# A change to a kernel

A Trainium2 kernel in raw Bass. Each change is traced through the code before it is run; then its result is given, and at the end why.

## The inputs

From the reference program:

~~~python
kernel_name = 'mk_conv_attn_hybrid_d2_conv_nchw128_r2_43427f'
~~~

The reference program's inputs, by name, type and shape:

~~~text
x: float32 [16, 64, 32, 32]
L0_conv_w_i2s: float32 [128, 64]
L0_conv_w_left: float32 [128, 32, 2]
L0_conv_b_left: float32 [128]
L0_conv_w_right: float32 [128, 32, 2]
L0_conv_b_right: float32 [128]
L0_conv_w_skip: float32 [64, 32]
L0_conv_b_skip: float32 [64]
L1_attn_W_in: float32 [64, 256]
L1_attn_W_delta: float32 [128, 128]
L1_attn_W_B: float32 [128, 128]
L1_attn_W_C: float32 [128, 128]
L1_attn_W_out: float32 [128, 64]
L1_attn_A: float32 [128, 128]
L1_attn_D: float32 [128]
L1_ffn_gate_w: float32 [32, 64]
L1_ffn_gate_b: float32 [32]
L1_ffn_weight1: float32 [32, 65, 256]
L1_ffn_weight2: float32 [32, 257, 64]
~~~

## The kernel

This version passes the check below. Parts that the changes do not touch are left out, as marked.

~~~python
from contextlib import ExitStack
import concourse.bass as bass
from concourse import mybir
F32 = mybir.dt.float32
BF16 = mybir.dt.bfloat16
ALU = mybir.AluOpType
ACT = mybir.ActivationFunctionType
AX = mybir.AxisListType
BATCH = 16
CH = 64
SIDE = 32
LEN = SIDE * SIDE
FEAT = CH // 2
STEPS = SIDE
INNER = 128
STATE = 128
EXPERTS = 32
TOPK = 8
HIDDEN = 256
BANK = 512
DMA = 16
START = 8
GROUP = 4
# ... lines 24 to 30 left out
CHUNKS = LEN // BANK
# ... lines 32 to 39 left out
def conv_phase(nc, x_pad, w_left, w_right, bias_left, bias_right, w_skip_left, w_skip_right, b_skip, x1_dram):
    with ExitStack() as ctx:
        def sb(name, shape, dt=F32):
            return ctx.enter_context(nc.sbuf_tensor(name, shape, dt))
        sem = Semaphores(nc, ctx, "conv")
# ... lines 45 to 56 left out
        pre = [ctx.enter_context(nc.psum_tensor(f"pre{c}", [128, 4, BANK], F32)) for c in range(CHUNKS)]
        weights_in, x_in, zeroed, state_zeroed = sem("weights_in"), sem("x_in"), sem("zeroed"), sem("state_zeroed")
# ... lines 59 to 64 left out
        passed = sem("passed")
# ... lines 66 to 188 left out
        def _(dve):
            dve.wait_ge(zeroed, START + 1)
            dve.wait_ge(weights_in, START + 7 * DMA)
            with dve.Fori(0, ROUNDS) as r:
# ... lines 193 to 212 left out
                def first(t):
# ... lines 214 to 223 left out
                for k in range(SKIPS):
# ... lines 225 to 230 left out
                    dve.scalar_tensor_tensor(
                        out=x1[k % 2][CH:128, :].rearrange("p (h w) -> p h w", w=SIDE),
                        in0=pre[k // 2 % 2][CH:128, k % 2, :].rearrange("p (h w) -> p h w", w=SIDE),
                        scalar=skip_b[CH:128, :],
                        in1=image(rows[h][CH:128, q, :], MARGIN + CIMG * c),
# ... lines 236 to 263 stand in the diff
            return ctx.enter_context(nc.sbuf_tensor(name, shape, dt))
        sem = Semaphores(nc, ctx, "proj")
        win = sb("win", [128, CHUNKS, 2 * INNER])
        wdelta, wb, wc, wmean = (sb("wdelta", [INNER, INNER]), sb("wb", [INNER, STATE]),
                                 sb("wc", [INNER, INNER]), sb("wmean", [128, 128]))
        eps = sb("eps", [128, 1])
# ... lines 270 to 281 stand in the diff
            ps(n) for n in ("mean_ps", "var_ps", "z_ps", "delta_ps", "b_ps", "c_ps"))
# ... lines 283 to 289 stand in the diff
        in_ready, xs_ready, z_ready = sem("in_ready"), sem("xs_ready"), sem("z_ready")
        out_ready, part1_ready, rest1_ready, part2_ready, part3_ready = (
            sem("out_ready"), sem("part1"), sem("rest1"), sem("part2"), sem("part3"))
# ... lines 293 to 299 stand in the diff
            for s in sem.made:
                sp.sem_inc(s, START)
            for d, s in ((wdelta, w_delta), (wb, w_b), (wc, w_c), (wmean, mean_w)):
                sp.dma_start(d[:, :], s).then_inc(weights_in, DMA)
            for c in range(CHUNKS):
                sp.dma_start(win[:, c, :], w_in[c, :, :]).then_inc(weights_in, DMA)
            def load(b, i, turn):
                sp.wait_ge(centred_ready, START + turn * 2)
                for c in range(CHUNKS):
                    sp.dma_start(x[i][CH * c:CH * c + CH, :],
                                 x1_dram[bass.ds(b, 1), :, BANK * c:BANK * c + BANK].rearrange("b c l -> (b c) l")
                                 ).then_inc(x_in[i], DMA)
            def store(b, i, turn):
                for c in range(CHUNKS):
                    n = b * CHUNKS + c
                    for ready, tile, dram in ((z_ready, z, z_dram), (readout_ready, readout, readout_dram),
# ... lines 316 to 339 stand in the diff
                    pe.matmul(xs_ps[c][:, :], win[:, c, 0:INNER], normed[i][:, :], start=True, stop=True)
# ... lines 341 to 412 stand in the diff
FOLD = 4
RING = 4
def scan_phase(nc, delta_dram, input_dram, readout_dram, a_t, selectors, y_dram):
    direct = [k % 4 == 3 for k in range(WIDTH)]
# ... lines 417 to 419 left out
    with ExitStack() as ctx:
        def sb(name, shape, dt=F32):
            return ctx.enter_context(nc.sbuf_tensor(name, shape, dt))
        sem = Semaphores(nc, ctx, "scan")
        states = [sb(f"states{j}", [STATE, WIDTH, BANK]) for j in range(2)]
        spread = sb("spread", [STATE, FOLD * BANK + FOLD])
        readout = sb("s_readout", [STATE, BANK])
        entering = [sb(f"entering{c}", [STATE, BANK]) for c in range(2)]
        parts = sb("s_parts", [128, GROUPS, BANK], BF16)
# ... lines 429 to 435 left out
        delta_ps = [ctx.enter_context(nc.psum_tensor(f"delta_ps{i}", [STATE, BANK], F32)) for i in range(RING)]
        decay = [sb(f"decay{i}", [STATE, BANK]) for i in range(RING)]
        y_ps = [ctx.enter_context(nc.psum_tensor(f"y_ps{h}", [128, BANK], F32)) for h in range(2)]
# ... lines 439 to 460 left out
        HALF = WIDTH // 2
# ... lines 462 to 467 left out
            def load_tokens(p, c):
                sp.dma_start(entering[c][:, :], input_dram[bass.ds(p, 1), :, :].rearrange("n p l -> (n p) l")
                             ).then_inc(entering_in[c], DMA)
# ... lines 471 to 649 left out
def gate_phase(nc, y_dram, z_dram, x1_dram, w_out, mean_w, identity, gate_w, gate_b, x2_dram, normed_dram, logit_dram):
    ROWS = 4 * FOLD
    SPAN = 128 // ROWS
    TILES = INNER * WIDTH * ROWS // 128 // INNER
    with ExitStack() as ctx:
        def sb(name, shape, dt=F32):
            return ctx.enter_context(nc.sbuf_tensor(name, shape, dt))
        def ps(name, rows=128):
            return ctx.enter_context(nc.psum_tensor(name, [rows, BANK], F32))
        sem = Semaphores(nc, ctx, "gate")
        wout, wmean, ident = sb("wout", [INNER, CH]), sb("g_wmean", [128, 128]), sb("g_ident", [128, 128])
        wgate, bgate = sb("wgate", [128, CHUNKS, EXPERTS]), sb("bgate", [CHUNKS * EXPERTS, 1])
        eps = sb("g_eps", [128, 1])
        y = [sb(f"g_y{i}", [128, CHUNKS, TILES, INNER]) for i in range(2)]
        z = [sb(f"g_z{i}", [INNER, CHUNKS, BANK]) for i in range(2)]
# ... lines 665 to 685 stand in the diff
        def _(sp):
            for s in sem.made:
                sp.sem_inc(s, START)
            for d, s in ((wout, w_out), (wmean, mean_w), (ident, identity), (bgate, gate_b)):
                sp.dma_start(d[:, :], s).then_inc(weights_in, DMA)
            sp.dma_start(wgate[:, :, :], gate_w).then_inc(weights_in, DMA)
            def load(b, i, turn):
                if not (isinstance(b, int) and b == 0):
                    sp.wait_ge(x2_ready, START + b - 1)
                sp.dma_start(y[i][:, :, :, :], y_dram[bass.ds(b * CHUNKS + 1, CHUNKS), :, :].rearrange(
                    "n r (s t d) -> (r s) n t d", s=SPAN, d=INNER)).then_inc(loaded[i], DMA)
                sp.dma_start(z[i][:, :, :], z_dram[bass.ds(b * CHUNKS, CHUNKS), :, :].rearrange("n p l -> p n l")
                             ).then_inc(loaded[i], DMA)
                for c in range(CHUNKS):
# ... lines 700 to 715 stand in the diff
            def turn_y(b, i, turn):
                pe.wait_ge(loaded[i], START + (turn + 1) * LOADS * DMA)
                for c in range(CHUNKS):
                    pe.wait_ge(gated_ready, START + b * CHUNKS)
                    for t in range(TILES):
                        mm = pe.transpose(turned_ps[c][:, 128 * t:128 * t + 128], y[i][:, c, t, :], ident[:, :])
                    mm.then_inc(turned, 1)
            def project_out(b, i, turn):
                pe.wait_ge(x2_ready, START + b)
                for c in range(CHUNKS):
                    pe.wait_ge(gated_ready, START + b * CHUNKS + c + 1)
                    pe.sem_inc(passed, 1)
                    mm = pe.matmul(out_ps[CH * c:CH * c + CH, :], wout[:, :], gated[:, c, :], start=True, stop=True)
                mm.then_inc(out_ready, 1)
            def mean(b, i, turn):
                pe.wait_ge(x2_ready, START + b + 1)
                pe.wait_ge(centred_ready, START + b)
                pe.matmul(mean_ps[:, :], wmean[:, :], x2[i][:, :], start=True, stop=True).then_inc(mean_ready, 1)
            def variance(b, i, turn):
                pe.wait_ge(square_ready, START + b + 1)
                pe.wait_ge(std_ready, START + b)
                pe.matmul(var_ps[:, :], wmean[:, :], square[:, :], start=True, stop=True).then_inc(var_ready, 1)
            def score(b, i, turn):
                pe.wait_ge(normed_ready, START + b + 1)
                pe.wait_ge(logits_ready, START + b)
                for c in range(CHUNKS):
# ... lines 742 to 748 stand in the diff
            act.wait_ge(weights_in, START + 5 * DMA)
            def gate_values(b, i, turn):
                act.wait_ge(loaded[i], START + (turn + 1) * LOADS * DMA)
                act.wait_ge(gated_ready, START + b * CHUNKS)
# ... lines 753 to 773 stand in the diff
                dve.wait_ge(swish_ready, START + b + 1)
                dve.wait_ge(out_ready, START + b)
                for c in range(CHUNKS):
                    dve.wait_ge(turned, START + b * CHUNKS + c + 1)
                    order = turned_ps[c][:, :].rearrange("p (t r s) -> p s t r", t=TILES, s=SPAN)
                    dve.tensor_tensor(gated[:, c, :].rearrange("p (s t r) -> p s t r", s=SPAN, t=TILES), order,
                                      swish[:, c, :].rearrange("p (s t r) -> p s t r", s=SPAN, t=TILES),
# ... lines 781 to 802 stand in the diff
        sem = Semaphores(nc, ctx, "expert")
        ident = sb("e_ident", [128, 128])
        w1 = sb("w1", [ROWS1, EXPERTS, HIDDEN])
        w2 = sb("w2", [128, HIDDEN // 128, EXPERTS, CH])
        w2_bias = sb("w2_bias", [1, EXPERTS, CH])
        ones = sb("ones", [1, BATCH])
        logits = [sb(f"e_logits{i}", [128, LEN]) for i in range(2)]
        probs = [sb(f"probs{i}", [128, LEN]) for i in range(2)]
        marked = [sb(f"marked{i}", [128, LEN]) for i in range(2)]
        chosen = [sb(f"chosen{q}", [128, LEN]) for q in range(QUADS)]
# ... lines 813 to 815 left out
        total = sb("total", [128, QUADS])
        share = sb("share", [128, QUADS])
        chosen_t = sb("chosen_t", [128, TILES, 128])
        normed = [sb(f"e_normed{i}", [CH, LEN]) for i in range(2)]
        normed_t = [sb(f"normed_t{i}", [128, TILES, CH]) for i in range(2)]
        pooled = sb("pooled", [ROWS1, BATCH, EXPERTS])
# ... lines 822 to 833 stand in the diff
        normed_in = [sem(f"normed_in{i}") for i in range(2)]
        top_ready, minus_ready, exp_ready, share_ready, probs_ready = (
            sem("top"), sem("minus"), sem("exp"), sem("share"), sem("probs"))
        best_ready, marked_ready, chosen_ready = sem("best"), sem("marked"), sem("chosen")
        chosen_turned, chosen_t_ready, normed_turned, normed_t_ready = (
            sem("chosen_turned"), sem("chosen_t"), sem("normed_turned"), sem("normed_t"))
        pooled_summed, pooled_ready = sem("pooled_summed"), sem("pooled")
# ... lines 841 to 871 stand in the diff
            sp.wait_ge(spread_zeroed, 1)
# ... lines 873 to 893 stand in the diff
                    pe.wait_ge(chosen_t_ready, q)
                for t in range(TILES):
                    mm = pe.transpose(chosen_ps[:, t, :], chosen[q][:, 128 * t:128 * t + 128], ident[:, :])
# ... lines 897 to 908 stand in the diff
                    if b:
                        pe.wait_ge(pooled_ready, b)
                    for t in range(TILES):
                        mm = pe.matmul(pooled_ps[:, 0:EXPERTS], normed_t[b % 2][:, t, :],
                                       chosen_t[:, t, EXPERTS * i:EXPERTS * i + EXPERTS],
                                       start=(t == 0), stop=(t == TILES - 1))
                    mm.then_inc(pooled_summed, 1)
            pe.wait_ge(weights_in, 4 * DMA)
            pe.wait_ge(ones_set, 2)
            pe.wait_ge(pooled_ready, BATCH)
            for e in range(EXPERTS):
                for h in range(2):
                    at = (e % 16 * 2 + h) * BATCH
                    mm = pe.matmul(work_ps[:, e // 16, at:at + BATCH], w1[:, e, 128 * h:128 * h + 128],
                                   pooled[:, :, e], start=True, stop=True)
                if e % 16 == 15:
                    mm.then_inc(hidden_summed, 1)
            for e in range(EXPERTS):
                if e % 16 == 0:
                    pe.wait_ge(hidden_ready, 2)
                out = work_ps[0:BATCH, e // 8, e % 8 * CH:e % 8 * CH + CH]
                for h in range(2):
                    pe.matmul(out, hidden[:, e, h, :], w2[:, h, e, :], start=(h == 0), stop=False)
                mm = pe.matmul(out, ones[:, :], w2_bias[:, e, :], start=False, stop=True)
                if e % 8 == 7:
                    mm.then_inc(results_summed, 1)
# ... lines 935 to 953 stand in the diff
                act.copy(chosen_t[:, 0:4, :], chosen_ps[:, 0:4, :])
                act.copy(chosen_t[:, 4:8, :], chosen_ps[:, 4:8, :]).then_inc(chosen_t_ready, 1)
                for i in range(GROUP):
                    b = q * GROUP + i
# ... lines 958 to 964 stand in the diff
                               work_ps[:, h, :], ACT.Gelu).then_inc(hidden_ready, 1)
        @block.gpsimd
        def _(pool):
            pool.memset(ones[:, :], 1.0).then_inc(ones_set, 1)
            pool.memset(spread[:, :, :, :], 0.0).then_inc(spread_zeroed, 1)
        @block.vector
        def _(dve):
            def top(q):
                dve.wait_ge(logits_in[q % 2], (q // 2 + 1) * DMA)
                dve.max(tops[:, q, :], logits[q % 2][:, :]).then_inc(top_ready, 1)
                dve.wait_ge(top_ready, q + 1)
                dve.tensor_scalar(minus[:, q:q + 1], tops[:, q, 0:1], -1.0, None, ALU.mult).then_inc(minus_ready, 1)
            def choose(q):
                dve.wait_ge(exp_ready, q + 1)
                dve.reciprocal(share[:, q:q + 1], total[:, q:q + 1]).then_inc(share_ready, 1)
                dve.wait_ge(share_ready, q + 1)
                dve.tensor_scalar(probs[q % 2][:, :], probs[q % 2][:, :], share[:, q:q + 1], None,
                                  ALU.mult).then_inc(probs_ready, 1)
                dve.wait_ge(probs_ready, q + 1)
                dve.max(best[:, q, :], probs[q % 2][:, :]).then_inc(best_ready, 1)
                dve.wait_ge(best_ready, q + 1)
                dve.match_replace(out=marked[q % 2][:, :], in_to_replace=best[:, q, :], in_values=probs[q % 2][:, :],
                                  imm_value=-1.0).then_inc(marked_ready, 1)
                dve.wait_ge(marked_ready, q + 1)
                dve.scalar_tensor_tensor(out=chosen[q][:, :], in0=marked[q % 2][:, :], scalar=-1.0,
                                         in1=probs[q % 2][:, :], op0=ALU.is_equal, op1=ALU.mult
# ... lines 991 to 1000 stand in the diff
                    dve.tensor_copy(pooled[0:CH, b, :], pooled_ps[:, 0:EXPERTS]).then_inc(pooled_ready, 1)
            for h in range(4):
# ... lines 1003 to 1015 stand in the diff
    import concourse.bacc as bacc
    from concourse.bass_utils import run_bass_kernel_spmd
    x = np.asarray(inputs["x"])
    f32 = np.float32
    arrays = {"x_pad": np.pad(x, ((0, 0), (0, 0), (0, 0), (0, PITCH - SIDE))).reshape(BATCH, CH, IMG)}
    i2s = np.asarray(inputs["L0_conv_w_i2s"])
# ... lines 1022 to 1056 left out
    readout = scratch("readout_dram", (PAIRS, STATE, BANK))
    z = scratch("z_dram", (PAIRS, INNER, BANK))
    y = scratch("y_dram", (PAIRS + 1, 4 * FOLD, WIDTH * INNER))
    x2 = scratch("x2_dram", (BATCH, CH, LEN))
    normed = scratch("normed_dram", (BATCH, CH, LEN))
    logits = scratch("logit_dram", (BATCH, EXPERTS, LEN))
# ... lines 1063 to 1071 left out
~~~

## The check

Each version is built for the chip and then run in the instruction-level simulator with its race detector on. The run must end, and the outputs must be finite and agree with the reference within bounds. A version can fail by a data race, a semaphore race, a deadlock, NaN or inf, wrong values, a read of memory that it has not written, or a refusal by the build. The simulator fills memory that was never written with NaN and refuses most reads of bytes that still belong to an earlier tile. The race detector takes semaphore waits and drains, with what follows from them, as order. Queue order serves between TensorE's matmuls and transposes, except in the row-tile case below; on another engine it does not order a compute instruction's write after an earlier compute instruction's read, whatever the distance. It also counts as data races, when nothing orders them, two engines on one PSUM bank and 32-partition quadrant, reads included; two matmuls from different row tiles of one tiling mode into one bank and quadrant; and two Pool instructions in which different Q7 cores both read or both write the same 16 partitions, the cores being counted from each operand's start partition. A wait on an engine's compute instruction covers its earlier compute instructions. Most reads of SBUF or PSUM bytes last written under another tensor's name are refused, padding included.

## Change 1, to the kernel above

~~~diff
--- before.py
+++ after.py
@@ -236,28 +236,22 @@
                         op0=ALU.add, op1=ALU.add).then_inc(x1_ready, 1)
 SPLITS = 3
 PAIRS = BATCH * CHUNKS
-def in_pairs(eng, *pieces):
-    def run(early, late, both=(0, 1)):
+def pipelined(eng, *pieces):
+    depth = max(behind for behind, _ in pieces)
+    lead = (depth + 1) // 2 * 2
+    def single_slot(n):
         for behind, piece in pieces:
-            if behind in both:
-                piece(*(late if behind else early))
-    LAST = BATCH // 2 - 1
-    run((0, 0, 0), None, (0,))
-    with eng.Fori(0, LAST) as turn:
-        run((turn * 2 + 1, 1, turn), (turn * 2, 0, turn))
-        run((turn * 2 + 2, 0, turn + 1), (turn * 2 + 1, 1, turn))
-    run((BATCH - 1, 1, LAST), (BATCH - 2, 0, LAST))
-    run(None, (BATCH - 1, 1, LAST), (1,))
-def load_ahead(eng, load, store):
-    LAST = BATCH // 2 - 1
-    for i in range(2):
-        load(i, i, 0)
-    with eng.Fori(0, LAST) as turn:
-        for i in range(2):
-            load(turn * 2 + 2 + i, i, turn + 1)
-            store(turn * 2 + i, i, turn)
-    for i in range(2):
-        store(BATCH - 2 + i, i, LAST)
+            if 0 <= n - behind < BATCH:
+                piece(n - behind, (n - behind) % 2, (n - behind) // 2)
+    for n in range(lead):
+        single_slot(n)
+    with eng.Fori(lead // 2, BATCH // 2) as turn:
+        for parity in range(2):
+            for behind, piece in pieces:
+                i, its_turn = (parity - behind) % 2, turn + (parity - behind) // 2
+                piece(its_turn * 2 + i, i, its_turn)
+    for n in range(BATCH, BATCH + depth):
+        single_slot(n)
 def project_phase(nc, x1_dram, w_in, w_delta, w_b, w_c, mean_w, delta_dram, input_dram, readout_dram, z_dram):
     with ExitStack() as ctx:
         def sb(name, shape, dt=F32):
@@ -270,12 +264,12 @@
         x = [sb(f"px{i}", [128, BANK]) for i in range(2)]
         centred, square, std = sb("centred", [128, BANK]), sb("square", [128, BANK]), sb("std", [128, BANK])
         normed = [sb(f"normed{i}", [128, BANK]) for i in range(2)]
-        xs = [sb(f"xs{c}", [INNER, BANK]) for c in range(2)]
-        z = [sb(f"z{c}", [INNER, BANK]) for c in range(2)]
-        readout = [sb(f"readout{c}", [INNER, BANK]) for c in range(2)]
-        inputs = [sb(f"inputs{c}", [INNER, BANK]) for c in range(2)]
-        parts = [sb(f"parts{c}", [INNER, SPLITS, BANK], BF16) for c in range(2)]
-        rest = [sb(f"rest{c}", [INNER, BANK]) for c in range(2)]
+        xs = [[sb(f"xs{i}{c}", [INNER, BANK]) for c in range(CHUNKS)] for i in range(2)]
+        z = [[sb(f"z{i}{c}", [INNER, BANK]) for c in range(CHUNKS)] for i in range(2)]
+        readout = [[sb(f"readout{i}{c}", [INNER, BANK]) for c in range(CHUNKS)] for i in range(2)]
+        inputs = [[sb(f"inputs{i}{c}", [INNER, BANK]) for c in range(CHUNKS)] for i in range(2)]
+        parts = [[sb(f"parts{i}{c}", [INNER, SPLITS, BANK], BF16) for c in range(CHUNKS)] for i in range(2)]
+        rest = [[sb(f"rest{i}{c}", [INNER, BANK]) for c in range(CHUNKS)] for i in range(2)]
         def ps(name):
             return ctx.enter_context(nc.psum_tensor(name, [128, BANK], F32))
         mean_ps, var_ps, z_ps, delta_ps, b_ps, c_ps = (
@@ -283,7 +277,7 @@
         xs_ps = [ps("xs_ps0"), ps("xs_ps1")]
         weights_in, eps_set = sem("weights_in"), sem("eps_set")
         x_in = [sem(f"x_in{i}") for i in range(2)]
-        stored = [sem(f"stored{c}") for c in range(2)]
+        stored = [sem(f"stored{i}") for i in range(2)]
         mean_ready, centred_ready, square_ready, var_ready, std_ready = (
             sem("mean"), sem("centred"), sem("square"), sem("var"), sem("std"))
         inverse_ready, normed_ready = sem("inverse"), sem("normed")
@@ -293,7 +287,6 @@
         readout_ready, input_ready = sem("readout"), sem("input")
         STORES = 4
         WEIGHTS = 4 + CHUNKS
-        passed = sem("passed")
         block = ctx.enter_context(nc.Block())
         @block.sync
         def _(sp):
@@ -316,24 +309,25 @@
                                               (input_ready, inputs, input_dram)):
                         sp.wait_ge(ready, START + n + 1)
                         sp.dma_start(dram[bass.ds(n, 1), :, :].rearrange("n p l -> (n p) l"),
-                                     tile[c][:, :]).then_inc(stored[c], DMA)
+                                     tile[i][c][:, :]).then_inc(stored[i], DMA)
                     sp.wait_ge(part3_ready, START + n + 1)
                     sp.dma_start(delta_dram[bass.ds(n, 1), :, :, :].rearrange("n s p l -> (n p) s l"),
-                                 parts[c][:, :, :]).then_inc(stored[c], DMA)
-            load_ahead(sp, load, store)
-            for c in range(CHUNKS):
-                sp.wait_ge(stored[c], START + BATCH * STORES * DMA)
+                                 parts[i][c][:, :, :]).then_inc(stored[i], DMA)
+            pipelined(sp, (0, load), (3, store))
+            for i in range(2):
+                sp.wait_ge(stored[i], START + BATCH // 2 * CHUNKS * STORES * DMA)
         @block.tensor
         def _(pe):
             pe.wait_ge(weights_in, START + WEIGHTS * DMA)
-            def norm(b, i, turn):
+            def mean(b, i, turn):
                 pe.wait_ge(x_in[i], START + (turn + 1) * CHUNKS * DMA)
                 pe.wait_ge(centred_ready, START + b)
                 pe.matmul(mean_ps[:, :], wmean[:, :], x[i][:, :], start=True, stop=True).then_inc(mean_ready, 1)
+            def variance(b, i, turn):
                 pe.wait_ge(square_ready, START + b + 1)
                 pe.wait_ge(std_ready, START + b)
                 pe.matmul(var_ps[:, :], wmean[:, :], square[:, :], start=True, stop=True).then_inc(var_ready, 1)
-            def project(b, i, turn):
+            def project_in(b, i, turn):
                 pe.wait_ge(normed_ready, START + b + 1)
                 for c in range(CHUNKS):
                     pe.wait_ge(xs_ready, START + b * CHUNKS)
@@ -341,72 +335,74 @@
                     pe.wait_ge(z_ready, START + b * CHUNKS + c)
                     pe.matmul(z_ps[:, :], win[:, c, INNER:], normed[i][:, :], start=True, stop=True
                               ).then_inc(in_ready, 1)
+            def project_out(b, i, turn):
                 for c in range(CHUNKS):
                     n = b * CHUNKS + c
                     pe.wait_ge(xs_ready, START + n + 1)
                     pe.wait_ge(rest1_ready, START + n)
-                    pe.matmul(delta_ps[:, :], wdelta[:, :], xs[c][:, :], start=True, stop=True)
+                    pe.matmul(delta_ps[:, :], wdelta[:, :], xs[i][c][:, :], start=True, stop=True)
                     pe.wait_ge(input_ready, START + n)
-                    pe.matmul(b_ps[:, :], wb[:, :], xs[c][:, :], start=True, stop=True)
+                    pe.matmul(b_ps[:, :], wb[:, :], xs[i][c][:, :], start=True, stop=True)
                     pe.wait_ge(readout_ready, START + n)
-                    pe.matmul(c_ps[:, :], wc[:, :], xs[c][:, :], start=True, stop=True).then_inc(out_ready, 1)
-            in_pairs(pe, (0, norm), (1, project))
+                    pe.matmul(c_ps[:, :], wc[:, :], xs[i][c][:, :], start=True, stop=True).then_inc(out_ready, 1)
+            pipelined(pe, (1, variance), (2, project_in), (0, mean), (2, project_out))
         @block.scalar
         def _(act):
             act.wait_ge(eps_set, START + 1)
-            def norm(b, i, turn):
+            def deviation(b, i, turn):
                 act.wait_ge(var_ready, START + b + 1)
                 act.wait_ge(normed_ready, START + b)
                 act.activation(std[:, :], var_ps[:, :], ACT.Sqrt, bias=eps[:, :]).then_inc(std_ready, 1)
-            def project(b, i, turn):
+            def move_in(b, i, turn):
                 for c in range(CHUNKS):
                     act.wait_ge(in_ready, START + b * CHUNKS + c + 1)
-                    act.wait_ge(stored[c], START + b * STORES * DMA)
-                    act.wait_ge(input_ready, START + b * CHUNKS)
-                    act.copy(xs[c][:, :], xs_ps[c][:, :]).then_inc(xs_ready, 1)
-                    act.copy(z[c][:, :], z_ps[:, :]).then_inc(z_ready, 1)
+                    act.wait_ge(stored[i], START + turn * CHUNKS * STORES * DMA)
+                    act.wait_ge(input_ready, START + (b - 1) * CHUNKS)
+                    act.copy(xs[i][c][:, :], xs_ps[c][:, :]).then_inc(xs_ready, 1)
+                    act.copy(z[i][c][:, :], z_ps[:, :]).then_inc(z_ready, 1)
+            def move_out(b, i, turn):
                 for c in range(CHUNKS):
                     act.wait_ge(out_ready, START + b * CHUNKS + c + 1)
-                    act.copy(parts[c][:, 0, :], delta_ps[:, :]).then_inc(part1_ready, 1)
-                    act.copy(readout[c][:, :], c_ps[:, :]).then_inc(readout_ready, 1)
-            in_pairs(act, (0, norm), (1, project))
+                    act.copy(parts[i][c][:, 0, :], delta_ps[:, :]).then_inc(part1_ready, 1)
+                    act.copy(readout[i][c][:, :], c_ps[:, :]).then_inc(readout_ready, 1)
+                for c in range(CHUNKS):
+                    act.wait_ge(rest1_ready, START + b * CHUNKS + c + 1)
+                    act.copy(parts[i][c][:, 1, :], rest[i][c][:, :]).then_inc(part2_ready, 1)
+            pipelined(act, (1, deviation), (2, move_in), (2, move_out))
         @block.gpsimd
         def _(pool):
             pool.memset(eps[:, :], 1e-5).then_inc(eps_set, 1)
-            def norm(b, i, turn):
+            def squares(b, i, turn):
                 pool.wait_ge(centred_ready, START + b + 1)
                 pool.wait_ge(var_ready, START + b)
                 pool.tensor_tensor(square[:, :], centred[:, :], centred[:, :], ALU.mult).then_inc(square_ready, 1)
-            def project(b, i, turn):
-                for c in range(CHUNKS):
-                    pool.wait_ge(rest1_ready, START + b * CHUNKS + c + 1)
-                    pool.sem_inc(passed, 1)
-                    pool.tensor_copy(parts[c][:, 1, :], rest[c][:, :]).then_inc(part2_ready, 1)
-            in_pairs(pool, (0, norm), (1, project))
+            pipelined(pool, (0, squares))
         @block.vector
         def _(dve):
-            def norm(b, i, turn):
+            def centre(b, i, turn):
                 dve.wait_ge(mean_ready, START + b + 1)
                 dve.wait_ge(normed_ready, START + b)
                 dve.tensor_tensor(centred[:, :], x[i][:, :], mean_ps[:, :], ALU.subtract).then_inc(centred_ready, 1)
+            def normalise(b, i, turn):
                 dve.wait_ge(std_ready, START + b + 1)
                 dve.reciprocal(std[:, :], std[:, :]).then_inc(inverse_ready, 1)
                 dve.wait_ge(inverse_ready, START + b + 1)
                 dve.tensor_tensor(normed[i][:, :], centred[:, :], std[:, :], ALU.mult).then_inc(normed_ready, 1)
-            def project(b, i, turn):
+            def rest_and_input(b, i, turn):
                 for c in range(CHUNKS):
                     n = b * CHUNKS + c
                     dve.wait_ge(out_ready, START + n + 1)
                     dve.wait_ge(part1_ready, START + n + 1)
-                    dve.wait_ge(stored[c], START + b * STORES * DMA)
-                    dve.tensor_tensor(rest[c][:, :], delta_ps[:, :], parts[c][:, 0, :],
+                    dve.wait_ge(stored[i], START + turn * CHUNKS * STORES * DMA)
+                    dve.tensor_tensor(rest[i][c][:, :], delta_ps[:, :], parts[i][c][:, 0, :],
                                       ALU.subtract).then_inc(rest1_ready, 1)
-                    dve.tensor_tensor(inputs[c][:, :], b_ps[:, :], xs[c][:, :], ALU.mult).then_inc(input_ready, 1)
+                    dve.tensor_tensor(inputs[i][c][:, :], b_ps[:, :], xs[i][c][:, :], ALU.mult).then_inc(input_ready, 1)
+            def third_part(b, i, turn):
                 for c in range(CHUNKS):
                     dve.wait_ge(part2_ready, START + b * CHUNKS + c + 1)
-                    dve.tensor_tensor(parts[c][:, 2, :], rest[c][:, :], parts[c][:, 1, :],
+                    dve.tensor_tensor(parts[i][c][:, 2, :], rest[i][c][:, :], parts[i][c][:, 1, :],
                                       ALU.subtract).then_inc(part3_ready, 1)
-            in_pairs(dve, (0, norm), (1, project))
+            pipelined(dve, (1, normalise), (0, centre), (2, rest_and_input), (2, third_part))
 GROUPS = 4
 WIDTH = INNER // GROUPS
 UNITS = PAIRS * GROUPS * WIDTH
@@ -665,21 +661,24 @@
         x1 = [sb(f"g_x1{i}", [128, BANK]) for i in range(2)]
         swish, gated = sb("swish", [INNER, CHUNKS, BANK]), sb("gated", [INNER, CHUNKS, BANK])
         x2 = [sb(f"g_x2{i}", [128, BANK]) for i in range(2)]
-        centred, square, std = sb("g_centred", [128, BANK]), sb("g_square", [128, BANK]), sb("g_std", [128, BANK])
+        centred = [sb(f"g_centred{i}", [128, BANK]) for i in range(2)]
+        std = [sb(f"g_std{i}", [128, BANK]) for i in range(2)]
+        square = sb("g_square", [128, BANK])
         normed = [sb(f"g_normed{i}", [128, BANK]) for i in range(2)]
         logits = [sb(f"g_logits{i}", [CHUNKS * EXPERTS, BANK]) for i in range(2)]
         turned_ps = [ps(f"turned_ps{c}") for c in range(CHUNKS)]
         out_ps, mean_ps, var_ps, logit_ps = ps("out_ps"), ps("g_mean_ps"), ps("g_var_ps"), ps("logit_ps")
         weights_in, eps_set = sem("weights_in"), sem("eps_set")
         loaded = [sem(f"loaded{i}") for i in range(2)]
-        stored = [sem(f"stored{i}") for i in range(2)]
+        x2_stored = [sem(f"x2_stored{i}") for i in range(2)]
+        scores_stored = [sem(f"scores_stored{i}") for i in range(2)]
         turned, swish_ready, gated_ready, out_ready, x2_ready = (
             sem("turned"), sem("swish"), sem("gated"), sem("out"), sem("x2"))
         mean_ready, centred_ready, square_ready, var_ready, std_ready = (
             sem("mean"), sem("centred"), sem("square"), sem("var"), sem("std"))
         inverse_ready, normed_ready, logit_ready, logits_ready = (
             sem("inverse"), sem("normed"), sem("logit"), sem("logits"))
-        LOADS, STORES = 2 + CHUNKS, 3 * CHUNKS
+        LOADS = 2 + CHUNKS
         passed = sem("passed")
         block = ctx.enter_context(nc.Block())
         @block.sync
@@ -700,16 +699,20 @@
                     sp.dma_start(x1[i][CH * c:CH * c + CH, :],
                                  x1_dram[bass.ds(b, 1), :, BANK * c:BANK * c + BANK].rearrange("b c l -> (b c) l")
                                  ).then_inc(loaded[i], DMA)
-            def store(b, i, turn):
-                for ready, tile, dram, height in ((x2_ready, x2, x2_dram, CH), (normed_ready, normed, normed_dram, CH),
-                                                  (logits_ready, logits, logit_dram, EXPERTS)):
-                    sp.wait_ge(ready, START + b + 1)
-                    for c in range(CHUNKS):
-                        sp.dma_start(dram[bass.ds(b, 1), :, BANK * c:BANK * c + BANK].rearrange("b c l -> (b c) l"),
-                                     tile[i][height * c:height * c + height, :]).then_inc(stored[i], DMA)
-            load_ahead(sp, load, store)
+            def store(b, i, ready, tile, dram, height, stored):
+                sp.wait_ge(ready, START + b + 1)
+                for c in range(CHUNKS):
+                    sp.dma_start(dram[bass.ds(b, 1), :, BANK * c:BANK * c + BANK].rearrange("b c l -> (b c) l"),
+                                 tile[i][height * c:height * c + height, :]).then_inc(stored[i], DMA)
+            def store_x2(b, i, turn):
+                store(b, i, x2_ready, x2, x2_dram, CH, x2_stored)
+            def store_scores(b, i, turn):
+                store(b, i, normed_ready, normed, normed_dram, CH, scores_stored)
+                store(b, i, logits_ready, logits, logit_dram, EXPERTS, scores_stored)
+            pipelined(sp, (0, load), (2, store_x2), (4, store_scores))
             for i in range(2):
-                sp.wait_ge(stored[i], START + BATCH // 2 * STORES * DMA)
+                sp.wait_ge(x2_stored[i], START + BATCH // 2 * CHUNKS * DMA)
+                sp.wait_ge(scores_stored[i], START + BATCH // 2 * 2 * CHUNKS * DMA)
         @block.tensor
         def _(pe):
             pe.wait_ge(weights_in, START + 5 * DMA)
@@ -742,7 +745,7 @@
                     mm = pe.matmul(logit_ps[EXPERTS * c:EXPERTS * c + EXPERTS, :], wgate[:, c, :], normed[i][:, :],
                                    start=True, stop=True)
                 mm.then_inc(logit_ready, 1)
-            in_pairs(pe, (0, turn_y), (1, mean), (0, project_out), (1, variance), (1, score))
+            pipelined(pe, (1, project_out), (0, turn_y), (1, mean), (3, score), (1, variance))
         @block.scalar
         def _(act):
             act.wait_ge(eps_set, START + 1)
@@ -753,21 +756,22 @@
                 act.activation(swish[:, :, :], z[i][:, :, :], ACT.Silu).then_inc(swish_ready, 1)
             def deviation(b, i, turn):
                 act.wait_ge(var_ready, START + b + 1)
-                act.wait_ge(normed_ready, START + b)
-                act.activation(std[:, :], var_ps[:, :], ACT.Sqrt, bias=eps[:, :]).then_inc(std_ready, 1)
+                act.wait_ge(normed_ready, START + b - 1)
+                act.activation(std[i][:, :], var_ps[:, :], ACT.Sqrt, bias=eps[:, :]).then_inc(std_ready, 1)
             def add_bias(b, i, turn):
                 act.wait_ge(logit_ready, START + b + 1)
-                act.wait_ge(stored[i], START + turn * STORES * DMA)
+                act.wait_ge(scores_stored[i], START + turn * 2 * CHUNKS * DMA)
                 act.activation(logits[i][:, :], logit_ps[0:CHUNKS * EXPERTS, :], ACT.Identity, bias=bgate[:, :]
                                ).then_inc(logits_ready, 1)
-            in_pairs(act, (0, gate_values), (1, deviation), (1, add_bias))
+            pipelined(act, (0, gate_values), (3, add_bias), (1, deviation))
         @block.gpsimd
         def _(pool):
             pool.memset(eps[:, :], 1e-5).then_inc(eps_set, 1)
-            with pool.Fori(0, BATCH) as b:
+            def squares(b, i, turn):
                 pool.wait_ge(centred_ready, START + b + 1)
                 pool.wait_ge(var_ready, START + b)
-                pool.tensor_tensor(square[:, :], centred[:, :], centred[:, :], ALU.mult).then_inc(square_ready, 1)
+                pool.tensor_tensor(square[:, :], centred[i][:, :], centred[i][:, :], ALU.mult).then_inc(square_ready, 1)
+            pipelined(pool, (0, squares))
         @block.vector
         def _(dve):
             def gate(b, i, turn):
@@ -781,22 +785,24 @@
                                       ALU.mult).then_inc(gated_ready, 1)
             def residual(b, i, turn):
                 dve.wait_ge(out_ready, START + b + 1)
-                dve.wait_ge(stored[i], START + turn * STORES * DMA)
+                dve.wait_ge(x2_stored[i], START + turn * CHUNKS * DMA)
                 dve.tensor_tensor(x2[i][:, :], out_ps[:, :], x1[i][:, :], ALU.add).then_inc(x2_ready, 1)
             def centre(b, i, turn):
                 dve.wait_ge(mean_ready, START + b + 1)
-                dve.wait_ge(normed_ready, START + b)
-                dve.tensor_tensor(centred[:, :], x2[i][:, :], mean_ps[:, :], ALU.subtract).then_inc(centred_ready, 1)
+                dve.wait_ge(normed_ready, START + b - 1)
+                dve.tensor_tensor(centred[i][:, :], x2[i][:, :], mean_ps[:, :], ALU.subtract).then_inc(centred_ready, 1)
             def normalise(b, i, turn):
                 dve.wait_ge(std_ready, START + b + 1)
-                dve.reciprocal(std[:, :], std[:, :]).then_inc(inverse_ready, 1)
+                dve.wait_ge(scores_stored[i], START + turn * 2 * CHUNKS * DMA)
+                dve.reciprocal(std[i][:, :], std[i][:, :]).then_inc(inverse_ready, 1)
                 dve.wait_ge(inverse_ready, START + b + 1)
-                dve.tensor_tensor(normed[i][:, :], centred[:, :], std[:, :], ALU.mult).then_inc(normed_ready, 1)
-            in_pairs(dve, (0, gate), (1, centre), (0, residual), (1, normalise))
+                dve.tensor_tensor(normed[i][:, :], centred[i][:, :], std[i][:, :], ALU.mult).then_inc(normed_ready, 1)
+            pipelined(dve, (1, residual), (0, gate), (1, centre), (2, normalise))
 QUADS = BATCH // GROUP
 def expert_phase(nc, logit_dram, normed_dram, x2_dram, identity, weight1, weight2, expert_dram, out_dram):
     TILES = LEN // 128
     ROWS1 = CH + 1
+    DUOS = BATCH // 2
     with ExitStack() as ctx:
         def sb(name, shape, dt=F32):
             return ctx.enter_context(nc.sbuf_tensor(name, shape, dt))
@@ -822,12 +828,12 @@
         hidden = sb("hidden", [128, EXPERTS, HIDDEN // 128, BATCH])
         results = sb("results", [BATCH, EXPERTS, CH])
         spread = sb("e_spread", [128, QUADS, GROUP, CH])
-        x2 = [sb(f"e_x2{i}", [CH, BANK]) for i in range(2)]
-        final = [sb(f"final{i}", [CH, BANK]) for i in range(2)]
+        x2 = [sb(f"e_x2{j}", [2 * CH, LEN]) for j in range(DUOS)]
         chosen_ps = ctx.enter_context(nc.psum_tensor("chosen_ps", [128, TILES, 128], F32))
         normed_ps = ctx.enter_context(nc.psum_tensor("normed_ps", [128, TILES, CH], F32))
         pooled_ps = ctx.enter_context(nc.psum_tensor("pooled_ps", [CH, BANK], F32))
         work_ps = ctx.enter_context(nc.psum_tensor("work_ps", [128, 4, BANK], F32))
+        turned_ps = [normed_ps[:, :, :], work_ps[:, 3, :].rearrange("p (t c) -> p t c", c=CH)]
         consts_in, weights_in, ones_set, spread_zeroed = (
             sem("consts_in"), sem("weights_in"), sem("ones_set"), sem("spread_zeroed"))
         logits_in = [sem(f"logits_in{i}") for i in range(2)]
@@ -841,31 +847,39 @@
         hidden_summed, hidden_ready, results_summed, results_ready = (
             sem("hidden_summed"), sem("hidden"), sem("results_summed"), sem("results"))
         results_out, spread_in = sem("results_out"), sem("spread_in")
-        x2_in = [sem(f"x2_in{i}") for i in range(2)]
+        x2_in = sem("x2_in")
         scattered, final_ready = sem("scattered"), sem("final")
-        stored = [sem(f"stored{i}") for i in range(2)]
-        PIECES = BATCH * CHUNKS
+        stored = sem("stored")
+        PIECES = DUOS * CHUNKS
         block = ctx.enter_context(nc.Block())
         @block.sync
         def _(sp):
             sp.dma_start(ident[:, :], identity).then_inc(consts_in, DMA)
-            for q in range(QUADS):
+            def load_logits(q):
                 if q >= 2:
                     sp.wait_ge(probs_ready, q - 1)
                 sp.dma_start(logits[q % 2][:, :], logit_dram[GROUP * q:GROUP * q + GROUP, :, :].rearrange(
                     "b e l -> (b e) l")).then_inc(logits_in[q % 2], DMA)
-                if q == 0:
-                    sp.dma_start(w1[:, :, :], weight1.rearrange("e d h -> d e h")).then_inc(weights_in, DMA)
-                    for h in range(2):
-                        sp.dma_start(w2[:, h, :, :], weight2[:, 128 * h:128 * h + 128, :].rearrange("e h o -> h e o")
-                                     ).then_inc(weights_in, DMA)
-                    sp.dma_start(w2_bias[:, :, :], weight2[:, HIDDEN:HIDDEN + 1, :].rearrange("e h o -> h e o")
-                                 ).then_inc(weights_in, DMA)
-                for i in range(GROUP):
-                    b = q * GROUP + i
-                    if b >= 2:
-                        sp.wait_ge(normed_turned, b - 1)
-                    sp.dma_start(normed[b % 2][:, :], normed_dram[b, :, :]).then_inc(normed_in[b % 2], DMA)
+            def load_tokens(b):
+                if b >= 2:
+                    sp.wait_ge(normed_turned, b - 1)
+                sp.dma_start(normed[b % 2][:, :], normed_dram[b, :, :]).then_inc(normed_in[b % 2], DMA)
+            load_logits(0)
+            load_logits(1)
+            load_tokens(0)
+            load_tokens(1)
+            sp.dma_start(w1[:, :, :], weight1.rearrange("e d h -> d e h")).then_inc(weights_in, DMA)
+            for h in range(2):
+                sp.dma_start(w2[:, h, :, :], weight2[:, 128 * h:128 * h + 128, :].rearrange("e h o -> h e o")
+                             ).then_inc(weights_in, DMA)
+            sp.dma_start(w2_bias[:, :, :], weight2[:, HIDDEN:HIDDEN + 1, :].rearrange("e h o -> h e o")
+                         ).then_inc(weights_in, DMA)
+            for b in range(2, BATCH):
+                load_tokens(b)
+                if b % GROUP == 2 and b // GROUP + 2 < QUADS:
+                    load_logits(b // GROUP + 2)
+            for j in range(DUOS):
+                sp.dma_start(x2[j][:, :], x2_dram[2 * j:2 * j + 2, :, :].rearrange("b c l -> (b c) l")).then_inc(x2_in, DMA)
             sp.wait_ge(results_ready, 4)
             sp.dma_start(expert_dram, results[:, :, :]).then_inc(results_out, DMA)
             sp.wait_ge(results_out, DMA)
@@ -873,21 +887,21 @@
             for i in range(GROUP):
                 sp.dma_start(spread[EXPERTS * i:EXPERTS * i + EXPERTS, :, i, :],
                              expert_dram.rearrange("(q i) e o -> i e q o", i=GROUP)[i, :, :, :]).then_inc(spread_in, DMA)
-            for n in range(PIECES + 2):
-                if n < PIECES:
-                    b, c = n // CHUNKS, n % CHUNKS
-                    if n >= 2:
-                        sp.wait_ge(final_ready, n - 1)
-                    sp.dma_start(x2[n % 2][:, :], x2_dram[b, :, BANK * c:BANK * c + BANK]).then_inc(x2_in[n % 2], DMA)
-                if n >= 2:
-                    b, c = (n - 2) // CHUNKS, n % CHUNKS
-                    sp.wait_ge(final_ready, n - 1)
-                    sp.dma_start(out_dram[b, :, BANK * c:BANK * c + BANK], final[n % 2][:, :]).then_inc(stored[n % 2], DMA)
-            for i in range(2):
-                sp.wait_ge(stored[i], PIECES // 2 * DMA)
+            for j in range(DUOS):
+                sp.wait_ge(final_ready, (j + 1) * CHUNKS)
+                sp.dma_start(out_dram[2 * j:2 * j + 2, :, :].rearrange("b c l -> (b c) l"), x2[j][:, :]).then_inc(stored, DMA)
+            sp.wait_ge(stored, DUOS * DMA)
         @block.tensor
         def _(pe):
             pe.wait_ge(consts_in, DMA)
+            def turn_tokens(b):
+                pe.wait_ge(normed_in[b % 2], (b // 2 + 1) * DMA)
+                if b >= 2:
+                    pe.wait_ge(normed_t_ready, b - 1)
+                for t in range(TILES):
+                    mm = pe.transpose(turned_ps[b % 2][:, t, :], normed[b % 2][:, 128 * t:128 * t + 128], ident[0:CH, 0:CH])
+                mm.then_inc(normed_turned, 1)
+            turn_tokens(0)
             for q in range(QUADS):
                 pe.wait_ge(chosen_ready, q + 1)
                 if q:
@@ -897,12 +911,8 @@
                 mm.then_inc(chosen_turned, 1)
                 for i in range(GROUP):
                     b = q * GROUP + i
-                    pe.wait_ge(normed_in[b % 2], (b // 2 + 1) * DMA)
-                    if b:
-                        pe.wait_ge(normed_t_ready, b)
-                    for t in range(TILES):
-                        mm = pe.transpose(normed_ps[:, t, :], normed[b % 2][:, 128 * t:128 * t + 128], ident[0:CH, 0:CH])
-                    mm.then_inc(normed_turned, 1)
+                    if b + 1 < BATCH:
+                        turn_tokens(b + 1)
                     if i == 0:
                         pe.wait_ge(chosen_t_ready, q + 1)
                     pe.wait_ge(normed_t_ready, b + 1)
@@ -935,19 +945,23 @@
             pe.wait_ge(spread_in, GROUP * DMA)
             pe.wait_ge(results_ready, 4)
             for n in range(PIECES):
-                b, c = n // CHUNKS, n % CHUNKS
+                j, c = n // CHUNKS, n % CHUNKS
+                first = 2 * j % GROUP
                 if n >= 4:
                     pe.wait_ge(final_ready, n - 3)
-                pe.matmul(work_ps[0:CH, n % 4, :], spread[:, b // GROUP, b % GROUP, :],
-                          chosen[b // GROUP][:, BANK * c:BANK * c + BANK], start=True, stop=True).then_inc(scattered, 1)
+                pe.matmul(work_ps[:, n % 4, :], spread[:, 2 * j // GROUP, first:first + 2, :].rearrange("p i c -> p (i c)"),
+                          chosen[2 * j // GROUP][:, BANK * c:BANK * c + BANK], start=True, stop=True).then_inc(scattered, 1)
         @block.scalar
         def _(act):
-            for q in range(QUADS):
+            def exponential(q):
                 act.wait_ge(minus_ready, q + 1)
                 if q >= 2:
                     act.wait_ge(chosen_ready, q - 1)
                 act.activation(probs[q % 2][:, :], logits[q % 2][:, :], ACT.Exp, bias=minus[:, q:q + 1],
                                accum_out=total[:, q:q + 1]).then_inc(exp_ready, 1)
+            for q in range(2):
+                exponential(q)
+            for q in range(QUADS):
                 act.wait_ge(chosen_turned, q + 1)
                 if q:
                     act.wait_ge(pooled_summed, GROUP * q)
@@ -958,7 +972,9 @@
                     act.wait_ge(normed_turned, b + 1)
                     if b >= 2:
                         act.wait_ge(pooled_summed, b - 1)
-                    act.copy(normed_t[b % 2][:, :, :], normed_ps[:, :, :]).then_inc(normed_t_ready, 1)
+                    act.copy(normed_t[b % 2][:, :, :], turned_ps[b % 2]).then_inc(normed_t_ready, 1)
+                if q + 2 < QUADS:
+                    exponential(q + 2)
             for h in range(2):
                 act.wait_ge(hidden_summed, h + 1)
                 act.activation(hidden[:, 16 * h:16 * h + 16, :, :].rearrange("p e h b -> p (e h b)"),
@@ -991,10 +1007,13 @@
                                          ).then_inc(chosen_ready, 1)
             dve.memset(pooled[CH:ROWS1, :, :], 1.0).then_inc(ones_set, 1)
             top(0)
+            top(1)
+            choose(0)
             for q in range(QUADS):
-                choose(q)
                 if q + 1 < QUADS:
-                    top(q + 1)
+                    choose(q + 1)
+                if q + 2 < QUADS:
+                    top(q + 2)
                 for i in range(GROUP):
                     b = q * GROUP + i
                     dve.wait_ge(pooled_summed, b + 1)
@@ -1003,13 +1022,11 @@
                 dve.wait_ge(results_summed, h + 1)
                 dve.tensor_copy(results[:, 8 * h:8 * h + 8, :].rearrange("p e o -> p (e o)"),
                                 work_ps[0:BATCH, h, :]).then_inc(results_ready, 1)
+            dve.wait_ge(x2_in, DUOS * DMA)
             for n in range(PIECES):
+                piece = x2[n // CHUNKS][:, BANK * (n % CHUNKS):BANK * (n % CHUNKS) + BANK]
                 dve.wait_ge(scattered, n + 1)
-                dve.wait_ge(x2_in[n % 2], (n // 2 + 1) * DMA)
-                if n >= 2:
-                    dve.wait_ge(stored[n % 2], (n // 2) * DMA)
-                dve.tensor_tensor(final[n % 2][:, :], work_ps[0:CH, n % 4, :], x2[n % 2][:, :],
-                                  ALU.add).then_inc(final_ready, 1)
+                dve.tensor_tensor(piece, work_ps[:, n % 4, :], piece, ALU.add).then_inc(final_ready, 1)
 def kernel(**inputs):
     import numpy as np
     from ml_dtypes import bfloat16
~~~

### Trace

1. The diff, hunk by hunk.
 - `in_pairs` and `load_ahead` become `pipelined`, with one delay per piece.
 - Project: `xs`, `z`, `readout`, `inputs`, `parts`, `rest` become `[i][c]`. `stored` goes by parity. `passed` goes. The part-1 copy moves from Pool to ScalarE. Pieces are split and reordered.
 - Gate: `centred` and `std` are doubled. `stored` splits into `x2_stored` and `scores_stored`. There are new delays on every engine.
 - Expert: there are eight `x2[j]` tiles of `[128, 1024]`, used in place. `turned_ps` alternates `normed_ps` with bank 3 of `work_ps`. Loads, exponentials and choices run earlier. The scatter handles two images per matmul.

2. `pipelined` by hand. For SP in project, depth is 3 and lead is 4. Slots 0..3 run load 0..3 and store(0). `Fori(2, 8)` at turn 2, parity 0, behind 3 gives i = 1, its_turn = 2 - 2 = 0, b = 1 = 4 - 3. Turn 7, parity 1 gives load(15) and store(12). Slots 16..18 give stores 13, 14, 15. Each batch appears once. For Pool, depth 0 gives `Fori(0, 8)` and batches 0..15. The indexing holds.

3. Does project deadlock? In slot n, PE runs variance(n-1), project_in(n-2), mean(n), project_out(n-2). DVE runs normalise(n-1), centre(n), rest(n-2), third(n-2). ACT runs deviation(n-1), move_in(n-2), move_out(n-2).
 - variance(n-1) needs square n, from centre(n-1) one slot earlier.
 - project_in c=1 needs z of c=0. ACT gives it after deviation(n-1), whose variance PE has already issued.
 - project_out c=1 needs rest of c=0. DVE gets there after centre(n), whose mean(n) precedes project_out on PE.
 - move_in(n-2) needs store(n-4), in SP slot n-1. That needs third_part(n-4), in DVE slot n-2.
 - move_out copies both part-0 pieces before waiting on `rest1_ready`, so PE's c=1 turn is not starved.

 Slots 0 to 2 wait on START or less for their predecessors, and `START + (b - 1) * CHUNKS` is 6 at b=0. Slots 16 to 18 only drain. No cycle is found.

4. Is `normed[i]` overwritten while project_in(b-2) reads it? normalise(b) has no direct wait for that. It waits `std_ready` b+1, which follows variance(b) in PE slot b+1. project_in(b-2) was in PE slot b, and a wait on PE's instruction covers its earlier ones. Closed by `dve.wait_ge(std_ready, START + b + 1)`.

5. The other project buffers.
 - `xs[i][c]`: `input_ready` at 8 + 2(b-1) covers both inputs of b-2, which follow the PE reads.
 - `z`, `readout`, `parts`, `inputs`: eight stores per turn, 128 increments, match `turn * CHUNKS * STORES * DMA`.
 - `rest[i][c]`: ScalarE's earlier read is covered by `part1_ready` of the new batch. DVE's own earlier read is covered by `stored[i]`, since the delta store waits for part 3.
 - `delta_ps`: DVE reads after ACT, through `part1_ready`. PE returns after `rest1_ready`.
 - `x[i]`: load at turn 1, i=1 (b=3) waits centred 8+2, so centre(1) is done.

 The final count is 8 + 8·2·4·16 = 1032, which is what SP issues per parity.

6. Can `stored[i]` be met by wrong increments? The z store of b can raise it while ACT repeats the wait for c=1 or DVE waits. That store needs `z_ready`, which ACT raises only after seeing the whole old total. The Trainium skill's DMA page warns that a later DMA's engine completions can fill an earlier count; here the old total is complete before any new DMA is issued. Closed.

7. Pool's removed block took `rest1_ready` and `passed` with it. ACT now holds `act.wait_ge(rest1_ready, START + b * CHUNKS + c + 1)`, and DVE's `part2_ready` wait has the new incrementer, alone. Nothing printed waits on `passed`. ScalarE may copy fp32 SBUF to bf16 SBUF.

8. Gate progress. In slot n, PE runs out(n-1), turn(n), mean(n-1), score(n-3), var(n-1). DVE runs residual(n-1), gate(n), centre(n-1), normalise(n-2). ACT runs gate_values(n), add_bias(n-3), deviation(n-1). SP runs load(n), x2 store(n-2), scores store(n-4).
 - score(n-3) needs normalise(n-3), DVE slot n-1.
 - normalise(n-2) needs scores store(n-4), whose add_bias(n-4) is in ACT slot n-1.
 - centre(n-1) waits normed 8+n-2, which normalise(n-3) gives.
 - var(n-1) needs squares after centre(n-1), which needs only PE work already issued.

 At n=4, normalise(2) waits for scores store(0), needing score(0) at PE slot 3, which is available. At n=17, score(14) and normalise(15) follow the same order.

9. Does residual(b) overwrite `x2[i]` before centre(b-2), on its own engine, has read it? DVE queue order does not suffice. `out_ready` b+1 comes from PE slot b+1, and PE's mean(b-1) in slot b waited `centred_ready` START + b-1, which is centre(b-2). Closed transitively. The DMA reader is closed by `x2_stored`.

10. Other gate buffers. `centred[i]` and `std[i]` are reused after normalise(b-2), through START + b-1. Pool's read precedes that through var and std. `normed[i]` waits for 64 increments per turn, four DMAs. The logits stores imply that score(b-2) has finished. add_bias's wait sees the old total already complete, since normalise(b) had it. `square` and `var_ps` keep their single-buffer waits.

11. Expert PSUM is 2 + 1 + 1 + 4 = 8 banks. `turned_ps[1]` is `[128, 8, 64]`, exactly 2 KiB. turn_tokens(b) waits normed_t b-1, so the copy of b-2 is finished. PE can write one bank while ACT reads the other. Bank 3 next takes results, after PE waited `normed_t_ready` 16. A start matmul clears the old written-bits there. All the transposes start at partition 0.

12. Expert progress. load_logits(2) follows load_tokens(2), which waits `normed_turned` 1; PE's turn_tokens(0) stands before the first chosen wait. load_logits(3) follows load_tokens(6), which needs turned 5, given by turn_tokens(4) inside b=3. DVE's top(2) precedes pooled copies 0..3 but needs only `probs_ready` 1 and turned 1. choose(2) needs exp(2) after ACT's copy of b=3, which needs pooled_summed 2. DVE copies those pooled results before choose(2). choose(3) follows pooled copies 4..7 likewise. The last quad has no choice left. No cycle.

13. Is `marked[q % 2]` rewritten unordered after the old read on DVE? exp(q) waits `chosen_ready` q-1 and choose(q) waits exp, so the read by choose(q-2) is covered. `probs` closes the same way, and `logits` by `probs_ready`.

14. Scatter: j=3 gives quad 1, first=2, batches 6 and 7. The lhsT is `[128, 128]`, zero outside each image's expert rows. Output rows (i c) match x2 rows (b c). n runs 0..15. Banks are reused after `final_ready` n-3. The in-place add reads and writes the same elements. `x2_in` waits for all 128 increments before the first read, and stores wait for both halves. SBUF: about 133 KB in the listed tiles plus 32 KB of x2, well below the roughly 208 KiB available.

15. No fault was found. The riskiest new access is the single-wait overwrite of `x2[i]` in gate's residual against DVE's own centre(b-2). It closes through `pe.wait_ge(centred_ready, START + b)` in mean, then `dve.wait_ge(out_ready, START + b + 1)`. The forecast is a pass, with the remaining doubt on left-out lines and on the builder's handling of the longer loops.

Verdict before the run: it passes the check (chance of passing: 88 in 100).

### Result

The version passed the check.

## Why change 1 passed

A near version deadlocked:

~~~text
DeadlockException: Deadlock detected!
simulate(): machine quiescent with 55 timeline(s) still parked — deadlock:
  core 0 I-15235: parked on SemWait { wait: SyncWait { sync_type: semaphore, id: 205, ant_name: Some("expert_normed_turned"), wait_mode: sem_ge_imm, wait_value: Some(2), wait_reg: None }, receive_overhead_ns: 0 }
  core 0 I-15311: parked on SemWait { wait: SyncWait { sync_type: semaphore, id: 202, ant_name: Some("expert_chosen"), wait_mode: sem_ge_imm, wait_value: Some(1), wait_reg: None }, receive_overhead_ns: 29 }
~~~

From that version to this one:

~~~diff
--- before.py
+++ after.py
@@ -856,21 +856,27 @@
         def _(sp):
             sp.dma_start(ident[:, :], identity).then_inc(consts_in, DMA)
-            for q in range(QUADS):
+            def load_logits(q):
                 if q >= 2:
                     sp.wait_ge(probs_ready, q - 1)
                 sp.dma_start(logits[q % 2][:, :], logit_dram[GROUP * q:GROUP * q + GROUP, :, :].rearrange(
                     "b e l -> (b e) l")).then_inc(logits_in[q % 2], DMA)
-                if q == 0:
-                    sp.dma_start(w1[:, :, :], weight1.rearrange("e d h -> d e h")).then_inc(weights_in, DMA)
-                    for h in range(2):
-                        sp.dma_start(w2[:, h, :, :], weight2[:, 128 * h:128 * h + 128, :].rearrange("e h o -> h e o")
-                                     ).then_inc(weights_in, DMA)
-                    sp.dma_start(w2_bias[:, :, :], weight2[:, HIDDEN:HIDDEN + 1, :].rearrange("e h o -> h e o")
-                                 ).then_inc(weights_in, DMA)
-                for i in range(GROUP):
-                    b = q * GROUP + i
-                    if b >= 2:
-                        sp.wait_ge(normed_turned, b - 1)
-                    sp.dma_start(normed[b % 2][:, :], normed_dram[b, :, :]).then_inc(normed_in[b % 2], DMA)
+            def load_tokens(b):
+                if b >= 2:
+                    sp.wait_ge(normed_turned, b - 1)
+                sp.dma_start(normed[b % 2][:, :], normed_dram[b, :, :]).then_inc(normed_in[b % 2], DMA)
+            load_logits(0)
+            load_logits(1)
+            load_tokens(0)
+            load_tokens(1)
+            sp.dma_start(w1[:, :, :], weight1.rearrange("e d h -> d e h")).then_inc(weights_in, DMA)
+            for h in range(2):
+                sp.dma_start(w2[:, h, :, :], weight2[:, 128 * h:128 * h + 128, :].rearrange("e h o -> h e o")
+                             ).then_inc(weights_in, DMA)
+            sp.dma_start(w2_bias[:, :, :], weight2[:, HIDDEN:HIDDEN + 1, :].rearrange("e h o -> h e o")
+                         ).then_inc(weights_in, DMA)
+            for b in range(2, BATCH):
+                load_tokens(b)
+                if b % GROUP == 2 and b // GROUP + 2 < QUADS:
+                    load_logits(b // GROUP + 2)
             for j in range(DUOS):
                 sp.dma_start(x2[j][:, :], x2_dram[2 * j:2 * j + 2, :, :].rearrange("b c l -> (b c) l")).then_inc(x2_in, DMA)
~~~

The easiest place to break was the start of `expert_phase`. DVE now runs `top(0)`, `top(1)`, `choose(0)`, and `top(1)` waits on `logits_in[1]`. PE passes `turn_tokens(0)` and then stops at `pe.wait_ge(chosen_ready, q + 1)`, with `normed_turned` at 1.

In the near version SP's queue placed the loads of tokens 0 to 3 before the logits of quad 1, and token 3 needs `normed_turned` 2. That value comes from `turn_tokens(1)`, which stands behind `chosen_ready` 1. `choose(0)` must supply it, but it stands behind `top(1)`. The message shows two links of this ring: `expert_normed_turned` with `wait_value: Some(2)` and `expert_chosen` with `wait_value: Some(1)`. It names no engines; placing the waits on SP and PE comes from the code.

`load_logits(1)` before `load_tokens(0)` breaks the ring. Later, `load_logits(2)` follows token 2 (turned 1), and `load_logits(3)` follows token 6 (turned 5, given by `turn_tokens(4)` during b=3).

The deciding rule comes from code and message: a load queued behind a wait cannot feed a wait that must clear first. The gate overwrite of `x2[i]` is also ordered, through `centred_ready` and then `out_ready`.

On a chip. No chip run of this version is shown, and a pass in the simulator leaves that open.

The trace in hindsight. The forecast was right. Step 12 decided the expert order, but only partly: it traced `load_logits(2)` and `load_logits(3)` and never the tightest link, `load_logits(1)` feeding `top(1)` ahead of `choose(0)`. That is where the near version stopped.

Step 3 is false in "Slots 0 to 2 wait on START or less for their predecessors": in slot 1, mean(1) waits for `centred_ready` START + 1 = 9, and in slot 2 load(2) waits for START + 2 = 10. Both are met by centre(0) and centre(1), so its conclusion stands. Step 1 is false in "There are new delays on every engine": Pool in gate runs `pipelined(pool, (0, squares))`, with no delay, which does not affect the forecast.

The pass settles, for the simulator, the doubt about left-out lines and the builder's longer loops.

To carry over. When a consumer is moved one stage ahead, as `top(1)` before `choose(0)`, check that the load feeding it is not queued behind a wait that only the later stage can release, starting with the first prefetched item.
